# A change to a kernel

A Trainium2 kernel in raw Bass. Each change is traced through the code before it is run; then its result is given, and at the end why.

## The inputs

The reference program's inputs, by name, type and shape:

~~~text
L0_attn_hidden_states: float32 [8, 256, 256]
L0_attn_wq: float32 [256, 2048]
L0_attn_wk: float32 [256, 512]
L0_attn_wv: float32 [256, 512]
L0_attn_wo: float32 [2048, 256]
L0_attn_query_scale: float32 [128]
L0_attn_key_scale: float32 [128]
L0_ffn_Wg: float32 [8, 256, 256]
L0_ffn_Wu: float32 [8, 256, 256]
L0_ffn_Wd: float32 [8, 256, 256]
L0_ffn_Ga: float32 [2, 256, 64]
L0_ffn_Gb: float32 [2, 64, 256]
L0_ffn_Ua: float32 [2, 256, 64]
L0_ffn_Ub: float32 [2, 64, 256]
L0_ffn_Da: float32 [2, 256, 64]
L0_ffn_Db: float32 [2, 64, 256]
L0_ffn_Wr: float32 [256, 8]
L0_ffn_temperature: float32 [1]
L0_c: float32 [8, 256]
L0_wmod: float32 [256, 1536]
~~~

## The kernel

This version passes the check below. Parts that the changes do not touch are left out, as marked.

~~~python
from contextlib import ExitStack
import numpy as np
import concourse.bass as bass
from concourse import mybir
F32 = mybir.dt.float32
F32R = mybir.dt.float32r
ALU = mybir.AluOpType
ACT = mybir.ActivationFunctionType
AX_X = mybir.AxisListType.X
P = 128
B, S, E = 8, 256, 256
H, KV, D = 16, 4, 128
G = H // KV
WIN, CAP, EPS = 128, 50.0, 1e-6
LN_EPS = 1e-5
NE, F, R, NL = 8, 256, 64, 2
TT = S // P
KT = E // P
NT = B * TT
SLOTS = H // 2
QKV = (2 * KV + H) * D
CHUNK = 512
CHUNKS = QKV // CHUNK
CENTER = 1.0 / np.e
LOWER, UPPER = 0.5 - float(np.log(4.0 / 3.0)), 0.5
SCALE = 1.0 / float(np.sqrt(D)) / CAP
ORDER = (NL, *range(NL), *range(NL + 1, NE))
WK, WQ, WV = 0, (1, 2, 4, 5), 3
PROJ = [("k", 0, 0), ("k", 0, 1), ("q", 0, 0), ("q", 0, 1), ("v", 0, 0), ("q", 1, 0),
        ("q", 1, 1), ("v", 0, 1), ("q", 2, 0), ("q", 2, 1), ("q", 3, 0), ("q", 3, 1)]
NP = len(PROJ)
ROT = [u for u in PROJ if u[0] != "v"]
NR = len(ROT)
NQ = NR - TT
RING = 4
SLOT_PROJ = [[(0, 8)], [(0, 9), (0, 10)], [(0, 11)], [(1, 0), (1, 1)], [(1, 2)], [(1, 3), (1, 4)], [(1, 5)], [(1, 6), (1, 7)]]
SLOT_TURN = [[(0, 5)], [(0, 6)], [(0, 7)], [(0, 8), (0, 9)], [(1, 0)], [(1, 1), (1, 2)], [(1, 3)], [(1, 4)]]
ALL = B * SLOTS
FIRST, LAST = -5, ALL + 1
LOADS = [("w", 0), ("w", 1), ("w", 3), ("w", 2), ("w", 4), ("w", 5), ("o", 0), ("o", 1), ("o", 2), ("o", 3)]
SLOT_SPLIT = {-5: [1], -4: [2], -3: [3], -2: [4], -1: [5], 0: [6], 1: [7], 2: [8], 3: [9]}
RAW_RING = 3
def rot_of(p):
    return ROT.index(PROJ[p])
def live(s):
    return 0 <= s < ALL
def units_of(s):
    b, i = divmod(s, SLOTS)
    return [(b + later, p) for later, p in SLOT_PROJ[i] if 0 <= b + later < B]
def turns_of(s):
    b, i = divmod(s, SLOTS)
    return [(b + later, r) for later, r in SLOT_TURN[i] if 0 <= b + later < B]
def turns_h(s):
    b, i = divmod(s, SLOTS)
    return i == 2 and 0 <= b < B - 1
def turn_list():
    order = [("h", 0)]
    for s in range(FIRST, LAST + 1):
        order += [("o", s - 2)] if live(s - 2) else []
        order += [("h", s // SLOTS + 1)] if turns_h(s) else []
        order += [("r", b, r) for b, r in turns_of(s)]
    return order
TURN_LIST = turn_list()
TURN = {key: n for n, key in enumerate(TURN_LIST)}
def build(nc, a, out):
    ctx = ExitStack()
    stage_a = ExitStack()
    def sb(name, shape, dt=F32, stack=ctx):
        return stack.enter_context(nc.sbuf_tensor(name, shape, dt))
    def ps(name, shape, stack=ctx):
        return stack.enter_context(nc.psum_tensor(name, shape, F32))
    def sem(name):
        return ctx.enter_context(nc.semaphore(name))
    with ctx:
        x_all = sb("x_all", [P, NT, E])
        modc = sb("modc", [P, B, 8])
        gates_a = sb("gates_a", [P, B, E])
        ident = sb("ident", [P, P])
        powers = sb("powers", [P, 16])
# ... lines 80 to 82 left out
        raw_e = sb("raw_e", [P, 2, 6, F])
        def sba(name, shape, dt=F32):
            return sb(name, shape, dt, stage_a)
        w_hi = sba("w_hi", [P, CHUNKS, KT, CHUNK], F32R)
        w_lo = sba("w_lo", [P, CHUNKS, KT, CHUNK], F32R)
        wo_hi = sba("wo_hi", [P, H, E], F32R)
        wo_lo = sba("wo_lo", [P, H, E], F32R)
        cs = sba("cs", [P, TT, 2, D])
        kcol = sba("kcol", [P, 1])
# ... lines 92 to 118 left out
        qks = sba("qks", [P, 2])
        cT = sba("cT", [P, KT, B])
        scT = sba("scT", [P, KT, B])
        raw_w = raw_e[:].rearrange("p a m f -> p (a m f)").rearrange("p (r k n) -> p r k n", r=RAW_RING, k=KT)
        wmod_sb = x_all[:, TT:TT + 6 * KT, :].rearrange("p (k j) e -> p k (j e)", k=KT)
        spare = gates_a[:].rearrange("p b e -> p (b e)")
        grow, gabs, gsgn, gfin = (spare[0:B, n * 2 * E:(n + 1) * 2 * E] for n in range(4))
        gates_dram = nc.dram_tensor("gate_rows_dram", (B, 2 * E), F32, kind="Internal").ap()
# ... lines 127 to 159 left out
        ps_s = ps("ps_s", [P, 2, 512], psum_a)
        ps_o = ps("ps_o", [P, 512], psum_a)
        ps_y = ps("ps_y", [P, 512], psum_a)
# ... lines 163 to 165 left out
        ps_d = ps("ps_d", [P, 2, 512])
        ps_t = ps("ps_t", [P, 2, 512])
        x_in = [sem("x_first"), sem("x_rest")]
        raw_in = [sem(f"raw_in{n}") for n in range(RAW_RING)]
        expert_in = [sem("expert_in0"), sem("expert_in1")]
        consts = sem("consts")
        wmod_in = sem("wmod_in")
        low_in = sem("low_in")
        out_done = sem("out_done")
        silu_c = sem("silu_c")
        mod_cols = sem("mod_cols")
        mod_rows = sem("mod_rows")
        mod_ready = sem("mod_ready")
        gate_rows = sem("gate_rows")
        gates_out = sem("gates_out")
        gates_in = sem("gates_in")
# ... lines 182 to 184 left out
        w_hi_done = sem("w_hi_done")
        w_lo_done = sem("w_lo_done")
# ... lines 187 to 220 left out
        y_gated = sem("y_gated")
# ... lines 222 to 251 left out
        acc_zero = sem("acc_zero")
        def later(value):
            return not isinstance(value, int) or value > 0
        block = ctx.enter_context(nc.Block())
        @block.sync
        def _(sp):
            sp.dma_start(wmod_sb[:, :, 0:2 * E], a["wmod"][:, :, 0:2 * E]).then_inc(wmod_in, 16)
            sp.wait_ge(wmod_in, 16)
            for c, (kind, n) in enumerate(LOADS):
                if c >= RAW_RING:
                    sp.wait_ge(w_lo_done, c - RAW_RING + 1)
                src = a["wqkv"][:, n] if kind == "w" else a["wo"][:, n]
                sp.dma_start(raw_w[:, c % RAW_RING], src).then_inc(raw_in[c % RAW_RING], 16)
                if c == 0:
                    sp.dma_start(wmod_sb[:, :, 2 * E:], a["wmod"][:, :, 2 * E:]).then_inc(wmod_in, 16)
                if c == 3:
                    sp.wait_ge(gate_rows, 5)
                    sp.dma_start(gates_dram, gfin).then_inc(gates_out, 16)
                    sp.wait_ge(gates_out, 16)
                    sp.dma_start(gates_a[:], gates_dram[:, 0:E].unsqueeze(0).broadcast_to([P, B, E])).then_inc(gates_in, 16)
                    sp.dma_start(x_all[:, TT:NT, :], a["x"][:, TT:NT, :]).then_inc(x_in[1], 16)
            sp.wait_ge(w_lo_done, len(LOADS))
            for e in range(2):
                sp.dma_start(raw_e[:, e], a["we"][:, e]).then_inc(expert_in[e], 16)
            sp.wait_ge(stage_a_done, 1)
            sp.dma_start(wr[:], a["wr"]).then_inc(wr_in, 16)
            sp.dma_start(lowA[:], a["lowA"]).then_inc(low_in, 16)
            sp.dma_start(lowB[:], a["lowB"]).then_inc(low_in, 16)
            sp.dma_start(tri[:], a["tri"]).then_inc(low_in, 16)
            sp.dma_start(temp[:], a["temp"]).then_inc(low_in, 16)
            sp.dma_start(gates_b[:], gates_dram[:, E:2 * E].unsqueeze(0).broadcast_to([P, B, E])).then_inc(gates_b_in, 16)
            def load(e, par):
                sp.wait_ge(we_split, 3 * (e - 1))
                sp.dma_start(raw_e[:, par], a["we"][:, e]).then_inc(expert_in[par], 16)
            with sp.Fori(1, NE // 2) as j:
                load(2 * j, 0)
                load(2 * j + 1, 1)
            for n in range(4):
                sp.wait_ge(final_add, n + 1)
                sp.dma_start(out[:, 4 * n:4 * n + 4, :], acc[:, 4 * n:4 * n + 4, :]).then_inc(out_done, 16)
            sp.wait_ge(out_done, 64)
        @block.tensor
        def _(pe):
            def three(dst, hi, lo, w_h, w_l, first, last):
                pe.matmul(dst, hi, w_h, start=first, stop=False, skip_group_check=True)
                pe.matmul(dst, hi, w_l, start=False, stop=False, skip_group_check=True)
                return pe.matmul(dst, lo, w_h, start=False, stop=last, skip_group_check=True)
            def modulation_columns(dst, blocks):
                for j, block_of in enumerate(blocks):
                    for et in range(KT):
                        for k in range(KT):
                            at = block_of * E + et * P
                            mm = pe.matmul(dst[:, (2 * j + et) * B:(2 * j + et + 1) * B], wmod_sb[:, k, at:at + P],
                                           scT[:, k, :], start=(j == 0 and et == 0 and k == 0), stop=(k == KT - 1),
                                           skip_group_check=True)
                mm.then_inc(mod_cols, 1)
            def bank_free(n):
                if n < 2:
                    return
                kind, *of = TURN_LIST[n - 2]
                if kind == "h":
                    pe.wait_ge(h_mod, 2 * of[0] + 2)
                elif kind == "o":
                    pe.wait_ge(o_split, of[0] + 1)
                elif of[1] < TT:
                    pe.wait_ge(k_split, TT * of[0] + of[1] + 1)
                else:
                    pe.wait_ge(q_split, NQ * of[0] + of[1] - TT + 1)
            def turn_h(b):
                n = TURN[("h", b)]
                if b == 0:
                    pe.wait_ge(consts, 80)
                bank_free(n)
                pe.wait_ge(ln_done, 2 * b + 2)
                for k in range(KT):
                    for t in range(TT):
                        mm = pe.transpose(ps_turn[:, n % 2, k * S + t * P:k * S + (t + 1) * P], xn[:, t, k * P:(k + 1) * P], ident[:])
                mm.then_inc(h_turned, 1)
            def turn_rows(b, r):
                n = TURN[("r", b, r)]
                bank_free(n)
                pe.wait_ge(rows_ready, NR * b + r + 1)
                for i in range(4):
                    mm = pe.transpose(ps_turn[:, n % 2, i * P:(i + 1) * P], rows[:, (NR * b + r) % RING, i, :], ident[:])
                mm.then_inc(rope_turned, 1)
            def turn_o(s):
                n = TURN[("o", s)]
                bank_free(n)
                pe.wait_ge(o_rows_ready, TT * s + TT)
                for t in range(TT):
                    for h in range(2):
                        mm = pe.transpose(ps_turn[:, n % 2, (2 * t + h) * P:(2 * t + h + 1) * P], o_rows[:, t, h, :], ident[:])
                mm.then_inc(o_turned, 1)
            def project(b, p):
                kind, g, t = PROJ[p]
# ... lines 347 to 357 left out
                for k in range(KT):
                    mm = three(ps_proj[:, u % 2, :], h_hi[:, k, t * P:(t + 1) * P], h_lo[:, k, t * P:(t + 1) * P],
                               w_hi[:, c, k, :], w_lo[:, c, k, :], k == 0, k == KT - 1)
                mm.then_inc(proj_ready, 1)
            def scores(s):
                b, i = divmod(s, SLOTS)
# ... lines 364 to 368 left out
                for t in range(TT):
                    q = slice(2 * pair, 2 * pair + 2)
                    mm = three(ps_s[:, t, :], kT_hi[:, b % 2, t, g, :], kT_lo[:, b % 2, t, g, :],
                               qT_hi[:, g % 2, q, :].rearrange("p h s -> p (h s)"),
                               qT_lo[:, g % 2, q, :].rearrange("p h s -> p (h s)"), True, True)
                mm.then_inc(scores_ready, 1)
            def weighted(s, t):
                b, i = divmod(s, SLOTS)
                pe.wait_ge(masked, 2 * s + 2)
                if s or t:
                    pe.wait_ge(o_rows_ready, TT * s + t)
                if i == 0:
                    pe.wait_ge(v_ready, TT * b + TT)
                for h in range(2):
                    for k in range(TT):
                        at = (2 * k + h) * S + t * P
                        mm = pe.matmul(ps_o[:, h * (D + 1):(h + 1) * (D + 1)], probs[:, s % 2, at:at + P],
                                       vaug[:, b % 2, k, i // 2, :], start=(h == 0 and k == 0), stop=(k == TT - 1),
                                       skip_group_check=True)
                mm.then_inc(pv_ready, 1)
            def out_proj(s):
                b, pair = divmod(s, SLOTS)
                pe.wait_ge(o_split, s + 1)
                if pair == 0 and b:
                    pe.wait_ge(y_gated, b)
                if b == 0:
                    pe.wait_ge(w_lo_done, LOADS.index(("o", pair // 2)) + 1)
                for t in range(TT):
                    for h in range(2):
                        mm = three(ps_y[:, t * E:(t + 1) * E], oT_hi[:, t, h, :], oT_lo[:, t, h, :],
                                   wo_hi[:, 2 * pair + h, :], wo_lo[:, 2 * pair + h, :],
                                   pair == 0 and t == 0 and h == 0, pair == SLOTS - 1 and h == 1)
                if pair == SLOTS - 1:
                    mm.then_inc(y_ready, 1)
            def slot(s):
                b, i = divmod(s, SLOTS)
                units, turns = units_of(s), turns_of(s)
                if live(s):
                    scores(s)
                if live(s - 2):
                    turn_o(s - 2)
                if turns_h(s):
                    turn_h(b + 1)
                if live(s - 1):
                    weighted(s - 1, 0)
                for bb, p in units[:1]:
                    project(bb, p)
                if live(s - 1):
                    weighted(s - 1, 1)
                for bb, r in turns[:1]:
                    turn_rows(bb, r)
                for bb, p in units[1:]:
                    project(bb, p)
                for bb, r in turns[1:]:
                    turn_rows(bb, r)
                if live(s - 2):
                    out_proj(s - 2)
            pe.wait_ge(silu_c, 1)
            pe.wait_ge(wmod_in, 16)
            modulation_columns(ps_s[:, 0, :], (0, 1))
            turn_h(0)
            slot(FIRST)
            pe.wait_ge(wmod_in, 32)
            modulation_columns(ps_o[:], (3, 4))
            for j, block_of in enumerate((2, 5)):
                for k in range(KT):
                    mm = pe.matmul(ps_s[0:B, 1, j * E:(j + 1) * E], scT[:, k, :],
                                   wmod_sb[:, k, block_of * E:(block_of + 1) * E],
                                   start=(j == 0 and k == 0), stop=(k == KT - 1), skip_group_check=True)
            mm.then_inc(mod_rows, 1)
            for s in range(FIRST + 1, 0):
                slot(s)
            pe.wait_ge(gate_rows, 1)
            pe.wait_ge(mod_ready, 2)
            for s in range(0, LAST + 1):
                slot(s)
            def turn_h2(n):
                pe.wait_ge(ln2_done, 4 * n + 4)
                if n >= 2:
                    pe.wait_ge(h2_mod, 4 * n - 4)
                for bb in range(2):
                    for k in range(KT):
                        for t in range(TT):
                            mm = pe.transpose((ps_t, ps_g)[n % 2][:, bb, k * S + t * P:k * S + (t + 1) * P],
                                              x2n[:, n % 2, 2 * bb + t, k * P:(k + 1) * P], ident[:])
                mm.then_inc(h2_turned, 1)
            def router_logits(n):
                pe.wait_ge(h2_mod, 4 * n + 4)
                if n == 0:
                    pe.wait_ge(wr_in, 16)
                for t in range(4):
                    for k in range(KT):
                        mm = pe.matmul(ps_u[:, 1, (4 * n + t) * NE:(4 * n + t + 1) * NE], h2f[:, n % 2, k, t * P:(t + 1) * P],
                                       wr[:, k, :], start=(n == 0 and t == 0 and k == 0), stop=(k == KT - 1),
                                       skip_group_check=True)
                mm.then_inc(logits_ready, 1)
            def low_rank(i):
                e, m = i // 3, i % 3
                if i == 0:
                    pe.wait_ge(low_in, 64)
                    pe.wait_ge(h2_mod, 16)
                if later(due := i - 1):
                    pe.wait_ge(we_added, due)
                for k in range(KT):
                    mm = pe.matmul(ps_t[:, i % 2, k * F:(k + 1) * F], lowA[:, e, m, k * P:(k + 1) * P], lowB[:, e, m, :],
                                   start=(k == 0), stop=True, skip_group_check=True)
                mm.then_inc(low_ready, 1)
# ... lines 476 to 508 left out
            def pair(j, first):
                for par in range(2):
                    e = 2 * j + par
                    for n in range(4):
                        gate_up(e, par, n)
                        if n:
                            down(e, par, n - 1)
                        elif not (first and par == 0):
                            down(e - 1, 1 - par, 3)
                        if first and par == 0 and n == 2:
                            for i in range(3, 6):
                                low_rank(i)
# ... lines 521 to 534 left out
        def _(act):
            act.dma_start(cT[:], a["cT"]).then_inc(c_in, 16)
            act.dma_start(x_all[:, 0:TT, :], a["x"][:, 0:TT, :]).then_inc(x_in[0], 16)
            act.dma_start(powers[:], a["powers"]).then_inc(consts, 16)
            act.dma_start(ident[:], a["ident"]).then_inc(consts, 16)
            act.dma_start(cs[:, 0], a["cs"][:, 0]).then_inc(consts, 16)
            act.dma_start(cs[:, 1], a["cs"][:, 1]).then_inc(consts, 16)
            act.dma_start(qks[:], a["qks"]).then_inc(consts, 16)
            act.wait_ge(c_in, 16)
            act.activation(scT[:], cT[:], ACT.Silu).then_inc(silu_c, 1)
            def split_w(c):
                kind, n = LOADS[c]
                dst = w_hi[:, n] if kind == "w" else wo_hi[:, 4 * n:4 * n + 4, :].rearrange("p (k h) e -> p k (h e)", k=KT)
                act.wait_ge(raw_in[c % RAW_RING], 16 * (c // RAW_RING + 1))
                act.activation(dst, raw_w[:, c % RAW_RING], ACT.Copy).then_inc(w_hi_done, 1)
            def modulate(b):
                n = TURN[("h", b)]
                act.wait_ge(h_turned, b + 1)
                if b:
                    act.wait_ge(h_split, b)
                for k in range(KT):
                    act.activation(hf[:, k, :], ps_turn[:, n % 2, k * S:(k + 1) * S], ACT.Identity,
                                   bias=modc[:, b, k:k + 1], scale=modc[:, b, 2 + k:3 + k]).then_inc(h_mod, 1)
            def h_head(b):
                act.wait_ge(h_mod, 2 * b + 2)
                if b:
                    act.wait_ge(proj_ready, NP * b)
                act.activation(h_hi[:], hf[:], ACT.Copy).then_inc(h_hi_done, 1)
            def square(b, p):
                u = NP * b + p
# ... lines 565 to 578 left out
            def k_head(b, r):
                n = TURN[("r", b, r)]
                act.wait_ge(rope_turned, NR * b + r + 1)
                if b == 0:
                    act.wait_ge(prologue_done, 1)
                if b >= 2:
                    act.wait_ge(scores_ready, SLOTS * (b - 1))
                act.activation(kT_hi[:, b % 2, r], ps_turn[:, n % 2, :].rearrange("p (h q) -> p h q", h=KV), ACT.Copy,
                               scale=kcol[:, 0:1]).then_inc(k_hi, 1)
            def q_head(b, r):
                kind, g, t = ROT[r]
                n = TURN[("r", b, r)]
                act.wait_ge(rope_turned, NR * b + r + 1)
                if (group := 4 * b + g) >= 2:
                    act.wait_ge(scores_ready, 2 * group - 2)
                act.activation(qT_hi[:, g % 2, :, t * P:(t + 1) * P], ps_turn[:, n % 2, :].rearrange("p (h q) -> p h q", h=4),
                               ACT.Copy).then_inc(q_hi, 1)
            def turned(b, r):
                if ROT[r][0] == "k":
                    k_head(b, r)
                else:
                    q_head(b, r)
            def soft(s):
                act.wait_ge(scores_ready, s + 1)
                act.activation(ps_s[:], ps_s[:], ACT.Tanh).then_inc(tanh_done, 1)
            def expo(s):
                act.wait_ge(tanh_done, s + 1)
                if s >= 2:
                    act.wait_ge(pv_ready, TT * (s - 1))
                act.activation(probs[:, s % 2, :], ps_s[:].rearrange("p k n -> p (k n)"), ACT.Exp, scale=CAP).then_inc(exp_done, 1)
            def o_head(s):
                n = TURN[("o", s)]
                act.wait_ge(o_turned, s + 1)
                act.activation(oT_hi[:].rearrange("p t h q -> p (t h q)"), ps_turn[:, n % 2, :], ACT.Copy).then_inc(o_hi, 1)
            def slot(s):
                b, i = divmod(s, SLOTS)
                units, turns = units_of(s), turns_of(s)
                if live(s):
                    soft(s)
                if live(s - 2):
                    o_head(s - 2)
                if turns_h(s):
                    modulate(b + 1)
                if live(s):
                    expo(s)
                for bb, p in units[:1]:
                    square(bb, p)
                for bb, r in turns[:1]:
                    turned(bb, r)
                for bb, p in units[1:]:
                    square(bb, p)
                for bb, r in turns[1:]:
                    turned(bb, r)
                if turns_h(s):
                    h_head(b + 1)
                for c in SLOT_SPLIT.get(s, ()):
                    split_w(c)
            def columns(n, src):
                cols = src[:, 0:4 * B].rearrange("p (j b) -> p b j", b=B)
                act.wait_ge(mod_cols, n + 1)
                act.activation(modc[:, :, 4 * n:4 * n + 2], cols[:, :, 0:2], ACT.Copy).then_inc(mod_ready, 1)
                act.activation(modc[:, :, 4 * n + 2:4 * n + 4], cols[:, :, 2:4], ACT.Copy, bias=1.0).then_inc(mod_ready, 1)
            columns(0, ps_s[:, 0, :])
            act.wait_ge(mod_ready, 2)
            modulate(0)
            h_head(0)
            split_w(0)
            slot(FIRST)
            columns(1, ps_o[:])
            for s in range(FIRST + 1, LAST + 1):
                slot(s)
            act.wait_ge(stage_a_done, 1)
            act.wait_ge(mod_ready, 4)
            def modulate2(n):
                act.wait_ge(h2_turned, n + 1)
                if n >= 2:
                    act.wait_ge(h2_split, n - 1)
                    act.wait_ge(logits_ready, n - 1)
                for bb in range(2):
                    for k in range(KT):
                        act.activation(h2f[:, n % 2, k, bb * S:(bb + 1) * S], (ps_t, ps_g)[n % 2][:, bb, k * S:(k + 1) * S],
                                       ACT.Identity, bias=modc[:, 2 * n + bb, 4 + k:5 + k],
                                       scale=modc[:, 2 * n + bb, 6 + k:7 + k]).then_inc(h2_mod, 1)
                act.wait_ge(h2_mod, 4 * n + 4)
                act.activation(h2_hi[:, :, n * 512:(n + 1) * 512], h2f[:, n % 2], ACT.Copy).then_inc(h2_hi_done, 1)
            def split_e(e, par, low=None):
                for m in range(3):
                    if low is None:
                        act.wait_ge(expert_in[par], 8 * e + 16 - 8 * par)
                    else:
                        act.wait_ge(we_added, 3 * low + m + 1)
                    if later(due := 16 * (e - 1) if m < 2 else 8 * (e - 1)):
                        act.wait_ge(gu_ready if m < 2 else down_ready, due)
                    sl = slice(2 * m, 2 * m + 2)
                    src = raw_e[:, par, sl, :] if low is None else we_f[:, low, sl, :]
                    act.activation(we_hi[:, par, sl, :], src, ACT.Copy).then_inc(we_hi_done, 1)
            def silu_of(m, f):
                act.wait_ge(gu_ready, 4 * m + 2 * f + 1)
                if later(due := 2 * m + f - 1):
                    act.wait_ge(mid_done, due)
                act.activation(silu[:, f, :], ps_g[:, f, :], ACT.Silu).then_inc(silu_done, 1)
            def mid_head(m, f, n):
                act.wait_ge(mid_done, 2 * m + f + 1)
                if later(due := 2 * (m - 1)):
                    act.wait_ge(down_ready, due)
                act.activation(mid_hi[:, n % 2, f, :], mid[:, f, :], ACT.Copy).then_inc(mid_hi_done, 1)
# ... lines 685 to 709 left out
        def _(dve):
            def norm_stats(b):
                dve.wait_ge(x_in[0] if b == 0 else x_in[1], 16)
                if b:
                    dve.wait_ge(ln_rstd, b)
                for t in range(TT):
                    dve.bn_stats(stats[:, t, :], x_all[:, TT * b + t, :]).then_inc(ln_dve, 1)
                dve.wait_ge(ln_dve, 4 * b + 2)
                if b:
                    dve.wait_ge(ln_done, 2 * b)
                for t in range(TT):
                    dve.bn_aggr(mv[:, t, :], stats[:, t, :]).then_inc(ln_dve, 1)
            def norm_rows(b):
                dve.wait_ge(ln_rstd, b + 1)
                if b:
                    dve.wait_ge(h_turned, b)
                for t in range(TT):
                    dve.tensor_scalar(xn[:, t, :], x_all[:, TT * b + t, :], mv[:, t, 0:1], rstd[:, t:t + 1],
                                      ALU.subtract, ALU.mult).then_inc(ln_done, 1)
            def split_w(c):
                kind, n = LOADS[c]
                lo, hi = (w_lo[:, n], w_hi[:, n]) if kind == "w" else (
                    v[:, 4 * n:4 * n + 4, :].rearrange("p (k h) e -> p k (h e)", k=KT) for v in (wo_lo, wo_hi))
                dve.wait_ge(w_hi_done, c + 1)
                dve.tensor_tensor(lo, raw_w[:, c % RAW_RING], hi, ALU.subtract).then_inc(w_lo_done, 1)
            def h_tail(b):
                dve.wait_ge(h_hi_done, b + 1)
                dve.tensor_tensor(h_lo[:], hf[:], h_hi[:], ALU.subtract).then_inc(h_split, 1)
            def rotate(b, p):
                if PROJ[p][0] == "v":
                    return
                n = NR * b + rot_of(p)
                t = PROJ[p][2]
                src = ps_proj[:, (NP * b + p) % 2, :].rearrange("p (h d) -> p h d", h=4).unsqueeze(1).broadcast_to([P, 2, 4, D])
                if b == 0:
                    dve.wait_ge(consts, 80)
                dve.wait_ge(square_ready, n + 1)
                if n >= 2:
                    dve.wait_ge(root_ready, n - 1)
                dve.tensor_reduce(ssq[:, n % 2, :], sq[:, n % 2], AX_X, ALU.add).then_inc(summed, 1)
                if n >= 2:
                    dve.wait_ge(rows_ready, n - 1)
                dve.tensor_tensor(prod[:, n % 2], src, cs[:, t].unsqueeze(2).broadcast_to([P, 2, 4, D]), ALU.mult).then_inc(rotated, 1)
            def inverse(b, p):
                if PROJ[p][0] == "v":
                    return
                n = NR * b + rot_of(p)
                dve.wait_ge(eps_added, n + 1)
                dve.reciprocal(rnorm[:, n % 2, :], roote[:, n % 2, :]).then_inc(rnorm_ready, 1)
# ... lines 759 to 770 left out
            def normalise(s, t):
                o = ps_o[:, 0:2 * (D + 1)].rearrange("p (h d) -> p h d", h=2)
                dve.wait_ge(pv_ready, TT * s + t + 1)
                dve.reciprocal(rden[:, t, :], o[:, :, D]).then_inc(rden_done, 1)
                dve.wait_ge(rden_done, TT * s + t + 1)
                if s:
                    dve.wait_ge(o_turned, s)
                dve.tensor_tensor(o_rows[:, t], o[:, :, 0:D], rden[:, t, :].unsqueeze(2).broadcast_to([P, 2, D]),
                                  ALU.mult).then_inc(o_rows_ready, 1)
            def o_tail(s):
                n = TURN[("o", s)]
                dve.wait_ge(o_hi, s + 1)
                dve.tensor_tensor(oT_lo[:].rearrange("p t h q -> p (t h q)"), ps_turn[:, n % 2, :],
                                  oT_hi[:].rearrange("p t h q -> p (t h q)"), ALU.subtract).then_inc(o_split, 1)
            def residual(b):
                if b == 0:
                    dve.wait_ge(gates_in, 16)
                dve.wait_ge(y_ready, b + 1)
                ga = gates_a[:, b, :].unsqueeze(1).broadcast_to([P, TT, E])
                dve.tensor_tensor(ygated[:], ps_y[:].rearrange("p (t e) -> p t e", t=TT), ga, ALU.mult).then_inc(y_gated, 1)
                dve.wait_ge(y_gated, b + 1)
                xb = x_all[:, TT * b:TT * b + TT, :]
                dve.tensor_tensor(xb, xb, ygated[:], ALU.add).then_inc(x_updated, 1)
                dve.wait_ge(x_updated, b + 1)
                for t in range(TT):
                    dve.bn_stats(stats2[:, t, :], x_all[:, TT * b + t, :]).then_inc(x2_stats, 1)
            def aggregate(b):
                dve.wait_ge(x2_stats, 2 * b + 2)
                for t in range(TT):
                    dve.bn_aggr(mv2[:, TT * b + t, :], stats2[:, t, :]).then_inc(x2_aggr, 1)
            def slot(s, pending):
                b, i = divmod(s, SLOTS)
                units, turns = units_of(s), turns_of(s)
                if i == 2 and 1 <= b <= B:
                    residual(b - 1)
                if live(s - 1):
                    normalise(s - 1, 0)
                if live(s - 2):
                    o_tail(s - 2)
                for bb, p in pending:
                    inverse(bb, p)
                if live(s - 1):
                    normalise(s - 1, 1)
                for bb, p in units[:1]:
                    rotate(bb, p)
                for bb, r in turns[:1]:
                    turned_tail(bb, r)
                for bb, p in units[:1]:
                    inverse(bb, p)
                for bb, p in units[1:]:
                    rotate(bb, p)
                for bb, r in turns[1:]:
                    turned_tail(bb, r)
                if i == 0 and 0 <= b < B - 1:
                    norm_stats(b + 1)
                if i == 1 and 0 <= b < B - 1:
                    norm_rows(b + 1)
                if turns_h(s):
                    h_tail(b + 1)
                if i == 3 and b >= 1:
                    aggregate(b - 1)
                for c in SLOT_SPLIT.get(s, ()):
                    split_w(c)
                return units[1:]
            norm_stats(0)
            norm_rows(0)
            dve.wait_ge(consts, 80)
            dve.scalar_tensor_tensor(kcol[:], qks[:, 0:1], SCALE, qks[:, 1:2], ALU.mult, ALU.mult).then_inc(prologue_done, 1)
            dve.memset(vaug[:, :, :, :, D:D + 1], 1.0).then_inc(prologue_done, 1)
            h_tail(0)
            split_w(0)
            pending = slot(FIRST, [])
            dve.wait_ge(mod_rows, 1)
            dve.tensor_copy(grow, ps_s[0:B, 1, :]).then_inc(gate_rows, 1)
            dve.wait_ge(gate_rows, 1)
            dve.scalar_tensor_tensor(gabs, grow, -1.0, grow, ALU.mult, ALU.max).then_inc(gate_rows, 1)
            dve.tensor_scalar(gsgn, grow, 0.0, 2.0, ALU.is_ge, ALU.mult).then_inc(gate_rows, 1)
            dve.wait_ge(gate_rows, 3)
            dve.tensor_scalar(gsgn, gsgn, -1.0, None, ALU.add).then_inc(gate_rows, 1)
            dve.wait_ge(gate_rows, 4)
            dve.scalar_tensor_tensor(gfin, gabs, 0.25, gsgn, ALU.max, ALU.mult).then_inc(gate_rows, 1)
            for s in range(FIRST + 1, LAST + 1):
                pending = slot(s, pending)
            residual(B - 1)
            aggregate(B - 1)
            dve.wait_ge(x2_aggr, 2 * B)
            dve.memset(ygated[:, 0, 0:1], 0.0).then_inc(stage_a_done, 1)
            def h2_tail(n):
                m = slice(n * 512, (n + 1) * 512)
                dve.wait_ge(h2_hi_done, n + 1)
                dve.tensor_tensor(h2_lo[:, :, m], h2f[:, n % 2], h2_hi[:, :, m], ALU.subtract).then_inc(h2_split, 1)
            def fold(low, e):
                for m3 in range(3):
                    i = 3 * low + m3
                    sl = slice(2 * m3, 2 * m3 + 2)
                    dve.wait_ge(expert_in[e % 2], 16 * (e // 2 + 1))
                    dve.wait_ge(low_ready, i + 1)
                    dve.tensor_tensor(we_f[:, low, sl, :], ps_t[:, i % 2, :].rearrange("p (k f) -> p k f", k=2),
                                      raw_e[:, e % 2, sl, :], ALU.add).then_inc(we_added, 1)
            def route():
                count = [0]
                def step(instruction):
                    count[0] += 1
                    instruction.then_inc(router, 1)
                    dve.wait_ge(router, count[0])
                def per_tile(v):
                    return r_s[:, v, :].unsqueeze(2).broadcast_to([P, NT, NE])
# ... lines 878 to 909 left out
            def split_e(e, par, low=None):
                for m in range(3):
                    sl = slice(2 * m, 2 * m + 2)
                    src = raw_e[:, par, sl, :] if low is None else we_f[:, low, sl, :]
                    dve.wait_ge(we_hi_done, 3 * e + m + 1)
                    dve.tensor_tensor(we_lo[:, par, sl, :], src, we_hi[:, par, sl, :], ALU.subtract).then_inc(we_split, 1)
            def product(m, f):
                dve.wait_ge(gu_ready, 4 * m + 2 * f + 2)
                dve.wait_ge(silu_done, 2 * m + f + 1)
                if later(due := 2 * m + f - 1):
                    dve.wait_ge(mid_split, due)
                dve.tensor_tensor(mid[:, f, :], ps_u[:, f, :], silu[:, f, :], ALU.mult).then_inc(mid_done, 1)
            def mid_tail(m, f, n):
                dve.wait_ge(mid_hi_done, 2 * m + f + 1)
                dve.tensor_tensor(mid_lo[:, n % 2, f, :], mid[:, f, :], mid_hi[:, n % 2, f, :], ALU.subtract).then_inc(mid_split, 1)
            def weights_of(e, par):
                if later(due := 16 * e - 16):
                    dve.wait_ge(acc_done, due)
                dve.tensor_copy(wcol[:, par, :], r_wf[:, :, e]).then_inc(wcol_ready, 1)
# ... lines 929 to 993 left out
        def _(pool):
            def inv_std(b):
                pool.wait_ge(ln_dve, 4 * b + 4)
                if b:
                    pool.wait_ge(ln_done, 2 * b)
                pool.tensor_tensor(veps[:], mv[:, :, 1], powers[:, 8:8 + TT], ALU.add).then_inc(veps_done, 1)
                pool.wait_ge(veps_done, b + 1)
                pool.tensor_tensor(rstd[:], veps[:], powers[:, 4:4 + TT], ALU.pow).then_inc(ln_rstd, 1)
            def norm_of(b, p):
                if PROJ[p][0] == "v":
                    return
                n = NR * b + rot_of(p)
                pool.wait_ge(summed, n + 1)
                if n >= 2:
                    pool.wait_ge(rnorm_ready, n - 1)
                pool.tensor_tensor(root[:, n % 2, :], ssq[:, n % 2, :], powers[:, 0:4], ALU.pow).then_inc(root_ready, 1)
                pool.wait_ge(root_ready, n + 1)
                pool.tensor_tensor(roote[:, n % 2, :], root[:, n % 2, :], powers[:, 12:16], ALU.add).then_inc(eps_added, 1)
# ... lines 1012 to 1025 left out
            def apply_mask(s):
                cross = [probs[:, s % 2, at:at + 2 * S].rearrange("p (h q) -> p h q", h=2) for at in (0, 2 * S)]
                pool.wait_ge(exp_done, s + 1)
                late, early = cross[0][:, :, P:S], cross[1][:, :, 0:P]
                pool.affine_select(late, late, pattern=[[0, 2], [-1, P]], base=0, channel_multiplier=1,
                                   compare_op=ALU.is_ge, fill=zero).then_inc(masked, 1)
                pool.affine_select(early, early, pattern=[[0, 2], [1, P]], base=0, channel_multiplier=-1,
                                   compare_op=ALU.is_ge, fill=zero).then_inc(masked, 1)
            def slot(s, pending):
                b, i = divmod(s, SLOTS)
                units = units_of(s)
                if i == 1 and 0 <= b < B - 1:
                    inv_std(b + 1)
                for bb, p in pending:
                    unit_rows(bb, p)
                if live(s):
                    apply_mask(s)
                for bb, p in units[:1]:
                    norm_of(bb, p)
                    unit_rows(bb, p)
                for bb, p in units[1:]:
                    norm_of(bb, p)
                return units[1:]
            zero = pool.to_reg(0.0)
            pool.wait_ge(consts, 80)
            inv_std(0)
            pending = []
            for s in range(FIRST, LAST + 1):
                pending = slot(s, pending)
            for part, ready in ((slice(0, NT - TT), B - 1), (slice(NT - TT, NT), B)):
                n = part.stop - part.start
                pool.wait_ge(x2_aggr, TT * ready)
                pool.tensor_tensor(veps2[:, part], mv2[:, part, 1], powers[:, 8:9].broadcast_to([P, n]), ALU.add).then_inc(ln2_veps, 1)
                pool.wait_ge(ln2_veps, 1 if n > TT else 2)
                pool.tensor_tensor(rstd2[:, part], veps2[:, part], powers[:, 4:5].broadcast_to([P, n]), ALU.pow).then_inc(ln2_rstd, 1)
            pool.wait_ge(stage_a_done, 1)
            pool.memset(acc[:], 0.0).then_inc(acc_zero, 1)
def tables():
    half = D // 2
# ... lines 1065 to 1069 left out
    powers = np.empty((P, 16), np.float32)
# ... lines 1071 to 1077 left out
def kernel(**inputs):
# ... lines 1079 to 1081 left out
    def tiles(m, width):
        return m.reshape(-1, P, width).transpose(1, 0, 2)
# ... lines 1084 to 1089 left out
        "wqkv": np.stack([tiles(blocks[c], CHUNK) for c in range(CHUNKS)], axis=1),
        "wo": tiles(v["attn_wo"], E).reshape(P, 4, KT, 2 * E),
        "wmod": tiles(v["wmod"], 6 * E),
# ... lines 1093 to 1103 left out
    aps = {n[3:]: nc.dram_tensor(n, x.shape, mybir.dt.from_np(x.dtype), kind="ExternalInput").ap() for n, x in arrays.items()}
    out = nc.dram_tensor("out", (P, NT, E), F32, kind="ExternalOutput").ap()
# ... lines 1106 to 1109 left out
~~~

## The check

Each version is built for the chip and then run in the instruction-level simulator with its race detector on. The run must end, and the outputs must be finite and agree with the reference within bounds. A version can fail by a data race, a semaphore race, a deadlock, NaN or inf, wrong values, a read of memory that it has not written, or a refusal by the build. The simulator fills memory that was never written with NaN and refuses most reads of bytes that still belong to an earlier tile.

## Change 1, to the kernel above

~~~diff
--- before.py
+++ after.py
@@ -26,8 +26,8 @@
 SCALE = 1.0 / float(np.sqrt(D)) / CAP
 ORDER = (NL, *range(NL), *range(NL + 1, NE))
 WK, WQ, WV = 0, (1, 2, 4, 5), 3
-PROJ = [("k", 0, 0), ("k", 0, 1), ("q", 0, 0), ("q", 0, 1), ("v", 0, 0), ("q", 1, 0),
-        ("q", 1, 1), ("v", 0, 1), ("q", 2, 0), ("q", 2, 1), ("q", 3, 0), ("q", 3, 1)]
+PROJ = [("k", 0, 0), ("k", 0, 1), ("q", 0, 0), ("q", 0, 1), ("v", 0, 0), ("v", 0, 1),
+        ("q", 1, 0), ("q", 1, 1), ("q", 2, 0), ("q", 2, 1), ("q", 3, 0), ("q", 3, 1)]
 NP = len(PROJ)
 ROT = [u for u in PROJ if u[0] != "v"]
 NR = len(ROT)
@@ -36,9 +36,11 @@
 SLOT_PROJ = [[(0, 8)], [(0, 9), (0, 10)], [(0, 11)], [(1, 0), (1, 1)], [(1, 2)], [(1, 3), (1, 4)], [(1, 5)], [(1, 6), (1, 7)]]
 SLOT_TURN = [[(0, 5)], [(0, 6)], [(0, 7)], [(0, 8), (0, 9)], [(1, 0)], [(1, 1), (1, 2)], [(1, 3)], [(1, 4)]]
 ALL = B * SLOTS
-FIRST, LAST = -5, ALL + 1
+FIRST, LAST = -3, ALL + 1
+FIRST_PROJ = {-3: (0, 1), -2: (2, 3), -1: (4, 5), 0: (6, 7), 1: (8, 9), 2: (10, 11)}
+FIRST_TURN = {-2: (0, 1), -1: (2, 3), 1: (4, 5), 2: (6, 7), 3: (8, 9)}
 LOADS = [("w", 0), ("w", 1), ("w", 3), ("w", 2), ("w", 4), ("w", 5), ("o", 0), ("o", 1), ("o", 2), ("o", 3)]
-SLOT_SPLIT = {-5: [1], -4: [2], -3: [3], -2: [4], -1: [5], 0: [6], 1: [7], 2: [8], 3: [9]}
+SLOT_SPLIT = {-3: [2], -2: [3], -1: [4], 0: [5], 1: [6], 3: [7], 5: [8], 7: [9]}
 RAW_RING = 3
 def rot_of(p):
     return ROT.index(PROJ[p])
@@ -46,10 +48,12 @@
     return 0 <= s < ALL
 def units_of(s):
     b, i = divmod(s, SLOTS)
-    return [(b + later, p) for later, p in SLOT_PROJ[i] if 0 <= b + later < B]
+    first = [(0, p) for p in FIRST_PROJ.get(s, ())]
+    return first + [(b + later, p) for later, p in SLOT_PROJ[i] if 0 < b + later < B]
 def turns_of(s):
     b, i = divmod(s, SLOTS)
-    return [(b + later, r) for later, r in SLOT_TURN[i] if 0 <= b + later < B]
+    first = [(0, r) for r in FIRST_TURN.get(s, ())]
+    return first + [(b + later, r) for later, r in SLOT_TURN[i] if 0 < b + later < B]
 def turns_h(s):
     b, i = divmod(s, SLOTS)
     return i == 2 and 0 <= b < B - 1
@@ -85,6 +89,9 @@
             return sb(name, shape, dt, stage_a)
         w_hi = sba("w_hi", [P, CHUNKS, KT, CHUNK], F32R)
         w_lo = sba("w_lo", [P, CHUNKS, KT, CHUNK], F32R)
+        landing = ExitStack()
+        raw_p = sb("raw_p", [P, CHUNKS, KT, CHUNK], F32, landing)
+        landing.close()
         wo_hi = sba("wo_hi", [P, H, E], F32R)
         wo_lo = sba("wo_lo", [P, H, E], F32R)
         cs = sba("cs", [P, TT, 2, D])
@@ -119,7 +126,10 @@
         qks = sba("qks", [P, 2])
         cT = sba("cT", [P, KT, B])
         scT = sba("scT", [P, KT, B])
-        raw_w = raw_e[:].rearrange("p a m f -> p (a m f)").rearrange("p (r k n) -> p r k n", r=RAW_RING, k=KT)
+        raw_o = raw_e[:].rearrange("p a m f -> p (a m f)").rearrange("p (r k n) -> p r k n", r=RAW_RING, k=KT)
+        def raw_w(c):
+            kind, n = LOADS[c]
+            return raw_p[:, n] if kind == "w" else raw_o[:, n % RAW_RING]
         wmod_sb = x_all[:, TT:TT + 6 * KT, :].rearrange("p (k j) e -> p k (j e)", k=KT)
         spare = gates_a[:].rearrange("p b e -> p (b e)")
         grow, gabs, gsgn, gfin = (spare[0:B, n * 2 * E:(n + 1) * 2 * E] for n in range(4))
@@ -166,10 +176,13 @@
         ps_d = ps("ps_d", [P, 2, 512])
         ps_t = ps("ps_t", [P, 2, 512])
         x_in = [sem("x_first"), sem("x_rest")]
-        raw_in = [sem(f"raw_in{n}") for n in range(RAW_RING)]
+        raw_in = [sem(f"raw_in{n}") for n in range(len(LOADS))]
         expert_in = [sem("expert_in0"), sem("expert_in1")]
-        consts = sem("consts")
-        wmod_in = sem("wmod_in")
+        wmod_in = [sem("wmod_first"), sem("wmod_rest")]
+        ident_in = sem("ident_in")
+        powers_in = sem("powers_in")
+        cs_in = sem("cs_in")
+        qks_in = sem("qks_in")
         low_in = sem("low_in")
         out_done = sem("out_done")
         silu_c = sem("silu_c")
@@ -255,21 +268,25 @@
         block = ctx.enter_context(nc.Block())
         @block.sync
         def _(sp):
-            sp.dma_start(wmod_sb[:, :, 0:2 * E], a["wmod"][:, :, 0:2 * E]).then_inc(wmod_in, 16)
-            sp.wait_ge(wmod_in, 16)
-            for c, (kind, n) in enumerate(LOADS):
-                if c >= RAW_RING:
-                    sp.wait_ge(w_lo_done, c - RAW_RING + 1)
-                src = a["wqkv"][:, n] if kind == "w" else a["wo"][:, n]
-                sp.dma_start(raw_w[:, c % RAW_RING], src).then_inc(raw_in[c % RAW_RING], 16)
-                if c == 0:
-                    sp.dma_start(wmod_sb[:, :, 2 * E:], a["wmod"][:, :, 2 * E:]).then_inc(wmod_in, 16)
+            sp.dma_start(wmod_sb[:, :, 0:2 * E], a["wmod"][:, :, 0:2 * E]).then_inc(wmod_in[0], 16)
+            for c in range(2):
+                sp.dma_start(raw_w(c), a["wqkv"][:, LOADS[c][1]]).then_inc(raw_in[c], 16)
+            sp.dma_start(ident[:], a["ident"]).then_inc(ident_in, 16)
+            sp.dma_start(cs[:], a["cs"]).then_inc(cs_in, 16)
+            for c in range(2, CHUNKS):
+                sp.dma_start(raw_w(c), a["wqkv"][:, LOADS[c][1]]).then_inc(raw_in[c], 16)
                 if c == 3:
-                    sp.wait_ge(gate_rows, 5)
-                    sp.dma_start(gates_dram, gfin).then_inc(gates_out, 16)
-                    sp.wait_ge(gates_out, 16)
-                    sp.dma_start(gates_a[:], gates_dram[:, 0:E].unsqueeze(0).broadcast_to([P, B, E])).then_inc(gates_in, 16)
-                    sp.dma_start(x_all[:, TT:NT, :], a["x"][:, TT:NT, :]).then_inc(x_in[1], 16)
+                    sp.dma_start(wmod_sb[:, :, 2 * E:], a["wmod"][:, :, 2 * E:]).then_inc(wmod_in[1], 16)
+            for c in range(CHUNKS, CHUNKS + RAW_RING):
+                sp.dma_start(raw_w(c), a["wo"][:, LOADS[c][1]]).then_inc(raw_in[c], 16)
+            sp.wait_ge(mod_rows, 1)
+            sp.dma_start(x_all[:, TT:NT, :], a["x"][:, TT:NT, :]).then_inc(x_in[1], 16)
+            sp.wait_ge(w_lo_done, CHUNKS + 1)
+            sp.dma_start(raw_w(CHUNKS + RAW_RING), a["wo"][:, RAW_RING]).then_inc(raw_in[CHUNKS + RAW_RING], 16)
+            sp.wait_ge(gate_rows, 5)
+            sp.dma_start(gates_dram, gfin).then_inc(gates_out, 16)
+            sp.wait_ge(gates_out, 16)
+            sp.dma_start(gates_a[:], gates_dram[:, 0:E].unsqueeze(0).broadcast_to([P, B, E])).then_inc(gates_in, 16)
             sp.wait_ge(w_lo_done, len(LOADS))
             for e in range(2):
                 sp.dma_start(raw_e[:, e], a["we"][:, e]).then_inc(expert_in[e], 16)
@@ -320,7 +337,7 @@
             def turn_h(b):
                 n = TURN[("h", b)]
                 if b == 0:
-                    pe.wait_ge(consts, 80)
+                    pe.wait_ge(ident_in, 16)
                 bank_free(n)
                 pe.wait_ge(ln_done, 2 * b + 2)
                 for k in range(KT):
@@ -379,6 +396,8 @@
                     pe.wait_ge(o_rows_ready, TT * s + t)
                 if i == 0:
                     pe.wait_ge(v_ready, TT * b + TT)
+                if s == 0 and t == 0:
+                    pe.wait_ge(mod_ready, 4)
                 for h in range(2):
                     for k in range(TT):
                         at = (2 * k + h) * S + t * P
@@ -389,8 +408,8 @@
             def out_proj(s):
                 b, pair = divmod(s, SLOTS)
                 pe.wait_ge(o_split, s + 1)
-                if pair == 0 and b:
-                    pe.wait_ge(y_gated, b)
+                if pair == 0:
+                    pe.wait_ge(y_gated, b) if b else pe.wait_ge(gate_rows, 1)
                 if b == 0:
                     pe.wait_ge(w_lo_done, LOADS.index(("o", pair // 2)) + 1)
                 for t in range(TT):
@@ -424,23 +443,20 @@
                 if live(s - 2):
                     out_proj(s - 2)
             pe.wait_ge(silu_c, 1)
-            pe.wait_ge(wmod_in, 16)
+            pe.wait_ge(wmod_in[0], 16)
             modulation_columns(ps_s[:, 0, :], (0, 1))
             turn_h(0)
             slot(FIRST)
-            pe.wait_ge(wmod_in, 32)
+            pe.wait_ge(wmod_in[1], 16)
             modulation_columns(ps_o[:], (3, 4))
             for j, block_of in enumerate((2, 5)):
                 for k in range(KT):
-                    mm = pe.matmul(ps_s[0:B, 1, j * E:(j + 1) * E], scT[:, k, :],
+                    mm = pe.matmul(ps_y[0:B, j * E:(j + 1) * E], scT[:, k, :],
                                    wmod_sb[:, k, block_of * E:(block_of + 1) * E],
                                    start=(j == 0 and k == 0), stop=(k == KT - 1), skip_group_check=True)
             mm.then_inc(mod_rows, 1)
-            for s in range(FIRST + 1, 0):
-                slot(s)
-            pe.wait_ge(gate_rows, 1)
             pe.wait_ge(mod_ready, 2)
-            for s in range(0, LAST + 1):
+            for s in range(FIRST + 1, LAST + 1):
                 slot(s)
             def turn_h2(n):
                 pe.wait_ge(ln2_done, 4 * n + 4)
@@ -535,18 +551,17 @@
         def _(act):
             act.dma_start(cT[:], a["cT"]).then_inc(c_in, 16)
             act.dma_start(x_all[:, 0:TT, :], a["x"][:, 0:TT, :]).then_inc(x_in[0], 16)
-            act.dma_start(powers[:], a["powers"]).then_inc(consts, 16)
-            act.dma_start(ident[:], a["ident"]).then_inc(consts, 16)
-            act.dma_start(cs[:, 0], a["cs"][:, 0]).then_inc(consts, 16)
-            act.dma_start(cs[:, 1], a["cs"][:, 1]).then_inc(consts, 16)
-            act.dma_start(qks[:], a["qks"]).then_inc(consts, 16)
+            act.dma_start(powers[:], a["powers"]).then_inc(powers_in, 16)
+            act.dma_start(qks[:], a["qks"]).then_inc(qks_in, 16)
             act.wait_ge(c_in, 16)
             act.activation(scT[:], cT[:], ACT.Silu).then_inc(silu_c, 1)
             def split_w(c):
                 kind, n = LOADS[c]
                 dst = w_hi[:, n] if kind == "w" else wo_hi[:, 4 * n:4 * n + 4, :].rearrange("p (k h) e -> p k (h e)", k=KT)
-                act.wait_ge(raw_in[c % RAW_RING], 16 * (c // RAW_RING + 1))
-                act.activation(dst, raw_w[:, c % RAW_RING], ACT.Copy).then_inc(w_hi_done, 1)
+                act.wait_ge(raw_in[c], 16)
+                if c >= CHUNKS:
+                    act.wait_ge(w_lo_done, CHUNKS)
+                act.activation(dst, raw_w(c), ACT.Copy).then_inc(w_hi_done, 1)
             def modulate(b):
                 n = TURN[("h", b)]
                 act.wait_ge(h_turned, b + 1)
@@ -638,13 +653,16 @@
                 act.wait_ge(mod_cols, n + 1)
                 act.activation(modc[:, :, 4 * n:4 * n + 2], cols[:, :, 0:2], ACT.Copy).then_inc(mod_ready, 1)
                 act.activation(modc[:, :, 4 * n + 2:4 * n + 4], cols[:, :, 2:4], ACT.Copy, bias=1.0).then_inc(mod_ready, 1)
+            split_w(0)
             columns(0, ps_s[:, 0, :])
             act.wait_ge(mod_ready, 2)
             modulate(0)
             h_head(0)
-            split_w(0)
+            split_w(1)
             slot(FIRST)
             columns(1, ps_o[:])
+            act.wait_ge(mod_rows, 1)
+            act.activation(grow, ps_y[0:B, :], ACT.Copy).then_inc(gate_rows, 1)
             for s in range(FIRST + 1, LAST + 1):
                 slot(s)
             act.wait_ge(stage_a_done, 1)
@@ -731,7 +749,7 @@
                 lo, hi = (w_lo[:, n], w_hi[:, n]) if kind == "w" else (
                     v[:, 4 * n:4 * n + 4, :].rearrange("p (k h) e -> p k (h e)", k=KT) for v in (wo_lo, wo_hi))
                 dve.wait_ge(w_hi_done, c + 1)
-                dve.tensor_tensor(lo, raw_w[:, c % RAW_RING], hi, ALU.subtract).then_inc(w_lo_done, 1)
+                dve.tensor_tensor(lo, raw_w(c), hi, ALU.subtract).then_inc(w_lo_done, 1)
             def h_tail(b):
                 dve.wait_ge(h_hi_done, b + 1)
                 dve.tensor_tensor(h_lo[:], hf[:], h_hi[:], ALU.subtract).then_inc(h_split, 1)
@@ -742,7 +760,7 @@
                 t = PROJ[p][2]
                 src = ps_proj[:, (NP * b + p) % 2, :].rearrange("p (h d) -> p h d", h=4).unsqueeze(1).broadcast_to([P, 2, 4, D])
                 if b == 0:
-                    dve.wait_ge(consts, 80)
+                    dve.wait_ge(cs_in, 16)
                 dve.wait_ge(square_ready, n + 1)
                 if n >= 2:
                     dve.wait_ge(root_ready, n - 1)
@@ -798,6 +816,14 @@
                 dve.wait_ge(x2_stats, 2 * b + 2)
                 for t in range(TT):
                     dve.bn_aggr(mv2[:, TT * b + t, :], stats2[:, t, :]).then_inc(x2_aggr, 1)
+            def gate_values():
+                dve.wait_ge(gate_rows, 1)
+                dve.scalar_tensor_tensor(gabs, grow, -1.0, grow, ALU.mult, ALU.max).then_inc(gate_rows, 1)
+                dve.tensor_scalar(gsgn, grow, 0.0, 2.0, ALU.is_ge, ALU.mult).then_inc(gate_rows, 1)
+                dve.wait_ge(gate_rows, 3)
+                dve.tensor_scalar(gsgn, gsgn, -1.0, None, ALU.add).then_inc(gate_rows, 1)
+                dve.wait_ge(gate_rows, 4)
+                dve.scalar_tensor_tensor(gfin, gabs, 0.25, gsgn, ALU.max, ALU.mult).then_inc(gate_rows, 1)
             def slot(s, pending):
                 b, i = divmod(s, SLOTS)
                 units, turns = units_of(s), turns_of(s)
@@ -834,23 +860,17 @@
                 return units[1:]
             norm_stats(0)
             norm_rows(0)
-            dve.wait_ge(consts, 80)
+            dve.wait_ge(qks_in, 16)
             dve.scalar_tensor_tensor(kcol[:], qks[:, 0:1], SCALE, qks[:, 1:2], ALU.mult, ALU.mult).then_inc(prologue_done, 1)
             dve.memset(vaug[:, :, :, :, D:D + 1], 1.0).then_inc(prologue_done, 1)
+            split_w(0)
             h_tail(0)
-            split_w(0)
-            pending = slot(FIRST, [])
-            dve.wait_ge(mod_rows, 1)
-            dve.tensor_copy(grow, ps_s[0:B, 1, :]).then_inc(gate_rows, 1)
-            dve.wait_ge(gate_rows, 1)
-            dve.scalar_tensor_tensor(gabs, grow, -1.0, grow, ALU.mult, ALU.max).then_inc(gate_rows, 1)
-            dve.tensor_scalar(gsgn, grow, 0.0, 2.0, ALU.is_ge, ALU.mult).then_inc(gate_rows, 1)
-            dve.wait_ge(gate_rows, 3)
-            dve.tensor_scalar(gsgn, gsgn, -1.0, None, ALU.add).then_inc(gate_rows, 1)
-            dve.wait_ge(gate_rows, 4)
-            dve.scalar_tensor_tensor(gfin, gabs, 0.25, gsgn, ALU.max, ALU.mult).then_inc(gate_rows, 1)
-            for s in range(FIRST + 1, LAST + 1):
+            split_w(1)
+            pending = []
+            for s in range(FIRST, LAST + 1):
                 pending = slot(s, pending)
+                if s == 4:
+                    gate_values()
             residual(B - 1)
             aggregate(B - 1)
             dve.wait_ge(x2_aggr, 2 * B)
@@ -1047,7 +1067,7 @@
                     norm_of(bb, p)
                 return units[1:]
             zero = pool.to_reg(0.0)
-            pool.wait_ge(consts, 80)
+            pool.wait_ge(powers_in, 16)
             inv_std(0)
             pending = []
             for s in range(FIRST, LAST + 1):
~~~

### Trace

1. The hunks in order.
- `PROJ`: both "v" units move to p=4,5; q group 1 moves to p=6,7. `ROT` keeps its order, but `rot_of` now maps p=6,7 to r=4,5.
- `FIRST`=-3, with `FIRST_PROJ`, `FIRST_TURN`, a new `SLOT_SPLIT`, and `units_of`/`turns_of` using the tables for b=0. `SLOT_PROJ` and `SLOT_TURN` are unaltered.
- `raw_p` is allocated and released before `wo_hi`; `raw_w(c)` replaces the ring; `raw_o` lies in `raw_e`.
- Semaphores: one `raw_in` per load, `wmod_in` a pair, `consts` split into `ident_in`, `powers_in`, `cs_in`, `qks_in`.
- Sync queue: new DMA order, with x's rest after `mod_rows` and gates last.
- PE: `ident_in`, a `mod_ready` 4 wait in `weighted`, a `gate_rows` wait in `out_proj`, gate rows into `ps_y`.
- ACT: `split_w` waits, two early splits, copy of `ps_y` to `grow`.
- DVE: `raw_w(c)`, `cs_in`, `gate_values` after slot 4, early splits. Pool: `powers_in`.

2. Does `raw_p` reach beyond the weights it overlays? CHUNKS = 24*128/512 = 6, so it is 6*2*512*4 = 24576 B. `wo_hi` is 16*256*4 = 16384 B and `wo_lo` the same, 32768 B together. The overlay covers `wo_hi` and the first 8192 B of `wo_lo`, nothing else, and the peak does not grow.

3. Can `wo_hi` be written while `raw_p` is read? ACT has `if c >= CHUNKS: act.wait_ge(w_lo_done, CHUNKS)`. DVE's sixth split is its last read of `raw_p`, and each DVE split waits `w_hi_done`, so ACT's reads are finished as well. `wo_lo` is written after `w_hi_done` 7, which follows the same wait.

4. `raw_o` slots: o0→0, o1→1, o2→2, o3→0. The o3 load waits `w_lo_done` 7, which is o0's split (c=6). The expert loads still wait for 10. Each `raw_in[c]` gets one increment of 16, so no two DMAs share a count; the Trainium skill's DMA page, "Why a DMA increments its semaphore by 16 and not by 1", says only the full 16 means that everything landed.

5. x's rest overwrites `wmod_sb` (tiles 2 to 13). Its wait is `mod_rows` 1, on the last modulation matmul. PE waited both `wmod_in` semaphores earlier, and the TensorE page states that MATMULs complete in program order. The overwrite is ordered.

6. `ps_y` now holds [8, 512] gate rows, one bank. `start` is true only at j=0, k=0, so the second half overwrites with clear bits. ACT reads it after `mod_rows` and increments `gate_rows` to 1; `out_proj(0)` waits for that. ACT may read both PSUM and write SBUF in fp32. DVE then takes `gate_rows` to 2, 3, 4, 5, each after the wait for 1, so the counts match the sync wait for 5. `gates_in` is wanted by `residual(0)` in slot 10, well after slot 4. `ps_o` is protected by `mod_ready` 4 before `weighted(0, 0)`, and `ps_s` by `mod_ready` 2 before slot -2.

7. First-batch weights: slot -3 uses c=0, slot -2 c=1, slot -1 c=2 (split in -3), slot 0 c=3 (split in -2), slot 1 c=4 (split in -1), slot 2 c=5 (split in 0). `out_proj` pairs 0, 2, 4, 6 run in slots 2, 4, 6, 8 against splits in slots 1, 3, 5, 7. Every split precedes its use by at least a slot.

8. First-batch turns. Slot -3 projects r0, r1, turned in -2. Slot -2 projects r2, r3, turned in -1. Slot 0 projects p6, p7 = r4, r5, turned in 1. Slot 1 gives r6, r7, turned in 2; slot 2 gives r8, r9, turned in 3. In each case the first unit was inverted in its own slot, and the second is inverted through `pending` before the next slot's turns. No circular order arises here. `q_head` for group 3 in slot 3 wants `scores_ready` 4, produced by `scores(3)` at the head of that slot.

9. Now the later batches, whose tables were left as they were although `PROJ` moved. For batch 1:
- slot 3: p0, p1;
- slot 4: p2, turn r0;
- slot 5: p3, p4, turns r1, r2;
- slot 6: p5, turn r3;
- slot 7: p6, p7, turn r4.

Before the change r4 was p=5, projected in slot 6. Now r4 is p=6, the first unit of slot 7 itself. Can a unit be turned in the slot that projects it?

10. Slot 7 on DVE, in order: `for bb, p in units[:1]: rotate(bb, p)` gives `rotate(1, 6)`; `for bb, r in turns[:1]: turned_tail(bb, r)` gives `turned_tail(1, 4)`; only then does `for bb, p in units[:1]: inverse(bb, p)` give `inverse(1, 6)`. With n = 10+4 = 14, that inverse raises `rnorm_ready` to 15.

11. What does `turned_tail(1, 4)` need? Its body is left out, as is that of `unit_rows`. The low part of q subtracts `qT_hi`, which `q_head(1, 4)` writes after `act.wait_ge(rope_turned, 15)`. PE's `turn_rows(1, 4)` makes that increment after `pe.wait_ge(rows_ready, 15)`. Pool makes row unit 14 in `norm_of(1, 6)` then `unit_rows(1, 6)`.

12. Do the rows need the inverse? `norm_of` ends at `roote`; `inverse` turns it into `rnorm`. The norm is per token, a per-partition value before the transpose and a per-column one after. `q_head` applies no scale, and `kcol` is per head dimension, so `rnorm` must enter in `unit_rows`. Its wait is unseen, but the data need is fixed by the printed lines: without it q would be unnormalised or raced in the passing version too.

13. The circle is then: DVE in `turned_tail(1, 4)` awaits `q_head(1, 4)`; ACT awaits `rope_turned` 15; PE awaits `rows_ready` 15; Pool awaits `rnorm_ready` 15; DVE issues `inverse(1, 6)` only after `turned_tail`. No older increment can supply count 15, since earlier inverses raise it to 14 only. DVE executes in strict queue order, so it cannot reach past its wait.

14. Would r4's turn in slot 7 be skipped? `turns_of(7)` has b=0, later=1, and `0 < 1 < 8` holds, so the entry is present. The remaining case, r5 = p7 turned in slot 8, would be safe through `pending`. The same circle returns in slot 7 of each batch with a successor.

15. Weighing: the overlay, the PSUM move and the split semaphores are ordered by printed waits. The unadjusted `SLOT_TURN` entry `(1, 4)` closes a four-engine wait cycle in slot 7 on every schedule, before any output is stored. The expected result is a hang; the only reservation is the unseen bodies of `unit_rows` and `turned_tail`.

Verdict before the run: it deadlocks (chance of passing: 4 in 100).

### Result

The version deadlocked.

~~~text
DeadlockException: Deadlock detected!
simulate(): machine quiescent with 15 timeline(s) still parked — deadlock:
  Core 0: PE waits for PL, PL waits for DVE, DVE waits for ACT, ACT waits for PE.
  The program has branches, so an instruction said to be still to come may never run.
  Core 0: PE is stuck at I-670 (Matmult, kernel.py:352): rows_ready (Sem150) is 14 and must be >= 15. PL I-10072 (TensorTensor, kernel.py:1044) would add 1, but comes 1 instruction after I-10071, where PL is stuck; 65 more instructions would add to it.
  Core 0: PL is stuck at I-10071 (EventSemaphore, just before kernel.py:1044): rnorm_ready (Sem148) is 14 and must be >= 15. DVE I-7415 (Reciprocal, kernel.py:776) would add 1, but comes 1 instruction after I-7413, where DVE is stuck; 65 more instructions would add to it.
  Core 0: DVE is stuck at I-7413 (TensorTensor, kernel.py:788): q_hi (Sem155) is 10 and must be
~~~

## Trying a fix

Steps 9 to 13 found this fault: the stuck Pool count `rnorm_ready` 14 of 15 and PE count `rows_ready` 14 of 15 are step 13's row unit 14. DVE shows `q_hi` 10 before the text is cut; r4 must move to slot index 0, beside r5.

~~~diff
--- before.py
+++ after.py
@@ -35,5 +35,5 @@
 RING = 4
 SLOT_PROJ = [[(0, 8)], [(0, 9), (0, 10)], [(0, 11)], [(1, 0), (1, 1)], [(1, 2)], [(1, 3), (1, 4)], [(1, 5)], [(1, 6), (1, 7)]]
-SLOT_TURN = [[(0, 5)], [(0, 6)], [(0, 7)], [(0, 8), (0, 9)], [(1, 0)], [(1, 1), (1, 2)], [(1, 3)], [(1, 4)]]
+SLOT_TURN = [[(0, 4), (0, 5)], [(0, 6)], [(0, 7)], [(0, 8), (0, 9)], [(1, 0)], [(1, 1), (1, 2)], [(1, 3)], []]
 ALL = B * SLOTS
 FIRST, LAST = -3, ALL + 1
~~~

In slot 8, r4 was inverted during slot 7 and r5 is inverted through `pending` before the turns, so the circle opens. Group 1 is first wanted by the scores of slot 10. `TURN_LIST` and all engines follow the same table, and batch 0 keeps `FIRST_TURN`. Ring room suffices: r8 is made in slot 10. The left-out waits and later phases, which the hang may have hidden, remain the risk. Chance of passing: 88 in 100.

The patched version passed the check.

The patched version passed in the simulator (it was not run on a chip), so the circle is gone. The patch cures the fault and keeps the new `PROJ`. It gives up r4's earlier turn for batches 1 to 7: slot index 7 now turns nothing and slot index 0 turns two units. The forecast's "all engines follow the same table" is too wide: Pool calls only `units_of(s)`. The forecast's "must move" is too strict: by the printed order, issuing `inverse` for `units[:1]` before `turned_tail` in DVE's `slot` would open this circle too, but that was not run.

## Why change 1 failed

The rule comes from the order of DVE's `slot`: a rotated unit may be turned only once its inverse has been issued earlier on that queue. Before the change r4 was p=5, the only unit of its slot, so it was inverted there, one slot before its turn.

A chip would hang too (not run). The waits are program instructions, and the skill pages call VectorE's queue strict FIFO.

The trace in hindsight. The forecast before the run was right. Steps 9 and 10 decided it, and step 13 named the same circle as the message.

Two asides are loose. Step 1 says that both "v" units move, but `("v", 0, 0)` already stood at p=4 and only `("v", 0, 1)` moved. Step 7 says that every split precedes its use by at least a slot, but c=0 is split in the prologue, and slot -3, the first slot, uses it.

Steps 11 and 12 rested partly on the unprinted bodies of `turned_tail` and `unit_rows`, inferring the need for `rnorm` from the data. The message settles both: Pool is stuck on `rnorm_ready` just before the instruction that would raise `rows_ready`, and DVE is stuck on `q_hi`. The trace named no second fault, and none showed: the patched version leaves the overlay, the `ps_y` move and the split semaphores of steps 2 to 6 in place, and it passed.

To carry over. When a list of work units is reordered while the slot tables index it by position, recompute for every batch which slot projects each unit and which turns it. Then check on each in-order queue that no wait stands ahead of an instruction that it depends on: here, that DVE issues the unit's `inverse` before the wait in its `turned_tail`.
